# Paged attention with rotary projections, LoRA, long convolution and expert gating

A Trainium2 kernel in raw Bass, and a series of changes to it. Each change is traced through the code, then its result is given.

The kernel handles the batch in two passes of `HALVES`, sixteen sequences each. In each pass TensorE projects the inputs with weight blocks that SP streams through a four-slot ring, and VectorE, GpSimd and ScalarE normalise, rotate and store queries, keys and values. Attention then runs in 128 steps per pass, one per sequence and KV head: TensorE writes scores to PSUM, VectorE adds the mask and takes the minimum, ScalarE exponentiates, and TensorE transposes the probabilities and multiplies by V. K and V pages sit in two buffers chosen by the parity of the sequence, which SP and Pool refill through page numbers read from `table`. Counting semaphores such as `masked`, `s_ready`, `k_free`, `v_free` and `pv_done` order the engines, with thresholds computed from the pass, sequence and head.

## The inputs

The reference program's inputs, by name, type and shape:

~~~text
x: float32 [32, 32, 512]
itok_Bx16_0_63: int32 [32, 16]
itok_B_207_1644: int32 [32]
itok_B_14_62: int32 [32]
L0_cond_Wq: float32 [4096, 512]
L0_cond_Wk: float32 [1024, 512]
L0_cond_Wv: float32 [1024, 512]
L0_cond_Wo: float32 [512, 4096]
L0_cond_q_norm_w: float32 [128]
L0_cond_k_norm_w: float32 [128]
L0_cond_k_cache: float32 [64, 32, 8, 128]
L0_cond_v_cache: float32 [64, 32, 8, 128]
L0_attn_Lambda_ri: float32 [64, 2]
L0_attn_p_ri: float32 [64, 2]
L0_attn_q_ri: float32 [64, 2]
L0_attn_Vc_ri: float32 [64, 64, 2]
L0_attn_Ct_ri: float32 [1, 64, 2]
L0_attn_Bp: float32 [64, 1]
L0_attn_D: float32 [1]
L0_attn_log_step: float32 [1]
L0_cond2_W: float32 [512, 512]
L0_cond2_b: float32 [512]
L0_cond2_lora_A: float32 [64, 512, 16]
L0_cond2_lora_B: float32 [64, 512, 16]
L0_ffn_W: float32 [512, 512]
L0_ffn_b: float32 [512]
L0_ffn_Wq: float32 [256, 512]
L0_ffn_Wk: float32 [256, 512]
L0_ffn_A: float32 [8, 16, 512]
L0_ffn_Bm: float32 [8, 512, 16]
~~~

## The kernel

This version passes the check below. Parts that the changes do not touch are left out, as marked.

~~~python
from contextlib import ExitStack
import numpy as np
import concourse.bass as bass
from concourse import mybir
F32 = mybir.dt.float32
F32R = mybir.dt.float32r
I32 = mybir.dt.int32
ALU = mybir.AluOpType
ACT = mybir.ActivationFunctionType
AX = mybir.AxisListType
ds = bass.ds
P = 128
BATCH, SEQ, HID = 32, 32, 512
D, HQ, HK = 128, 32, 8
PAGES, PSIZE, NPP = 64, 32, 16
LC = NPP * PSIZE
LK = LC + SEQ
HALVES = 2
HB = BATCH // HALVES
HT = HB * SEQ
TILES = HT // P
KC = HID // P
GU = 4
UNITS = HK // GU
SLOTS = 4
NSTATE = 64
RANK, NLORA = 16, 64
EXPERTS, DK = 8, 32
GRP = P // RANK
NGRP = HB // GRP
BLOCKS = 24
PROJ = 12 * TILES
KU = 2 * TILES
NQK = 10 * TILES
LAG = 6
STEPS = HB * HK
QUADS = STEPS // GU
BIG = 1e30
MAGIC = 12582912.0
TWO_PI = 2.0 * np.pi
C1 = 6.28125
C2 = float(np.float32(round((TWO_PI - C1) * 2.0 ** 21) / 2.0 ** 21))
C3 = float(np.float32(TWO_PI - C1 - C2))
PI_LO = 3.14159250
EPS = 1e-6
POOL_PAGES = 12
SCALE = 1.0 / float(np.sqrt(D))
LORA_SCALING = 2.0
CONST_PARTS = [("ident", P), ("iota", LC), ("invf", D // 2), ("seqpos", 1), ("lmask", GRP * SEQ),
               ("opr", 4), ("opi", 4), ("omr", 4), ("omi", 4)]
CONST_AT = {}
_at = 0
for _name, _n in CONST_PARTS:
    CONST_AT[_name] = (_at, _at + _n)
    _at += _n
NCONST = _at
def constants():
    c = np.zeros((P, NCONST), np.float64)
    p = np.arange(P)
    def put(name, a):
        c[:, CONST_AT[name][0]:CONST_AT[name][1]] = a
    put("ident", np.eye(P))
    put("iota", np.arange(LC)[None, :])
    power = (10000.0 ** (np.arange(0, D, 2) / D)).astype(np.float32)
    put("invf", (np.float32(1.0) / power)[None, :])
# ... lines 66 to 73 left out
    turn = TWO_PI * ((freq[:, :, None] * np.arange(HID)[None, None, :]) % HID) / HID
    dft = np.stack([np.cos(turn), -np.sin(turn)], 1) * (2.0 / HID)
    return c.astype(np.float32), np.ascontiguousarray(dft.reshape(P, 2 * 4 * HID), dtype=np.float32)
def build(nc, xT_d, w_d, amat_d, bmT_d, kpages_d, vpages_d, lA_d, lB_d, rows_d, vcT_d, bp_d, dls_d,
          norm_d, bias_d, table_d, lens_d, lens_td, ids_d, const_d, dft_d, out_d):
    kn_d = nc.dram_tensor("k_new", (BATCH, UNITS, D, GU * SEQ), F32, kind="Internal").ap()
    vn_d = nc.dram_tensor("v_new", (BATCH * SEQ, HK * D), F32, kind="Internal").ap()
    kp_t = nc.dram_tensor("conv_kernel", (2 * HID,), F32, kind="Internal")
    kp_d = kp_t.ap()
    with ExitStack() as ctx:
        def sb(name, shape, dt=F32):
            return ctx.enter_context(nc.sbuf_tensor(name, shape, dt))
        def sem(name):
            return ctx.enter_context(nc.semaphore(name))
        PS = ctx.enter_context(nc.psum_tensor("PS", [P, 8 * 512], F32))
        def bank(n):
            return PS[:, 512 * n:512 * (n + 1)]
        KSZ, VSZ = (NPP + 1) * HK * PSIZE, 5 * HK * D
        with nc.sbuf_tensor("qo_parts", [P, HB * HQ * SEQ], F32R) as qo_parts, \
                nc.sbuf_tensor("ring_parts", [P, SLOTS * KC * 512], F32R) as ring_parts, \
                nc.sbuf_tensor("kv_parts", [P, 2 * (KSZ + VSZ)], F32R) as kv_parts:
            pass
        qo = sb("qo", [P, HB * HQ * SEQ])
        ring = sb("ring", [P, SLOTS * KC * 512])
        kv = sb("kv", [P, 2 * (KSZ + VSZ)])
        qs = sb("qs", [P, 2, GU * D])
        prob = sb("prob", [P, 2, LK])
        probT = sb("probT", [P, 2, 5 * P])
        mask = sb("mask", [P, LK])
        junk = sb("junk", [P, 512])
        trig = sb("trig", [P, 2 * HALVES * TILES * D // 2])
        normw = sb("normw", [P, 2, D])
        consts = sb("consts", [P, NCONST])
        bias = sb("bias", [P, 2 * KC])
        lens_i = sb("lens_i", [P, HALVES * TILES], I32)
        lens_bi = sb("lens_bi", [P, BATCH], I32)
        lens_b = sb("lens_b", [P, BATCH])
        table = sb("table", [1, BATCH * NPP], I32)
        ids = sb("ids", [1, BATCH], I32)
        ss = sb("ss", [P, 2, 4 * TILES])
        rstd = sb("rstd", [P, 4, 4 * TILES])
        smin = sb("smin", [P, 8])
        rsum = sb("rsum", [P, 8])
        rinv = sb("rinv", [P, 8])
        small = sb("small", [P, 5, 32])
        def con(name):
            a, b = CONST_AT[name]
            return consts[:, a:b]
        ident = con("ident")
        oT = qo[:, :].rearrange("p (b n t) -> p b n t", b=HB, n=HQ)
        oT_lo = qo_parts[:, :].rearrange("p (b n t) -> p b n t", b=HB, n=HQ)
        def slot_lo(n):
            return ring_parts[:, n * 2048:(n + 1) * 2048].rearrange("p (c n) -> p c n", c=KC)
        def slot(n):
            return ring[:, n * 2048:(n + 1) * 2048].rearrange("p (c n) -> p c n", c=KC)
        def kbuf(u):
            return kv[:, u * KSZ:(u + 1) * KSZ].rearrange("p (j g t) -> p j g t", g=HK, t=PSIZE)
        def vbuf(u):
            at = 2 * KSZ + u * VSZ
            return kv[:, at:at + VSZ].rearrange("p (c n) -> p c n", c=5)
# ... lines 134 to 150 left out
        def part(at, n):
            return qo[:, at:at + n]
# ... lines 153 to 178 left out
        S = part(10240, 32).rearrange("p (r v c) -> p r v c", r=2, v=4)
# ... lines 180 to 186 left out
        angc = part(13824, 512)
        misc_in = sem("misc_in")
        table_in = sem("table_in")
        dft_in = sem("dft_in")
        x_in = sem("x_in")
        w_in = [sem(f"w_in{n}") for n in range(SLOTS)]
# ... lines 193 to 197 left out
        kn_out = [sem(f"kn_out{n}") for n in range(2)]
        vn_out = [sem(f"vn_out{n}") for n in range(2)]
        kp_out = sem("kp_out")
        out_done = sem("out_done")
        rope_ready = sem("rope_ready")
        ang_ready = sem("ang_ready")
        trig_ready = sem("trig_ready")
        bpb_ready = sem("bpb_ready")
        bvec_ready = sem("bvec_ready")
        gain_ready = sem("gain_ready")
        newton = sem("newton")
        mask_ready = sem("mask_ready")
        rinv_ready = sem("rinv_ready")
        gate = sem("gate")
        roots_ready = sem("roots_ready")
        kern_ready = sem("kern_ready")
        krow_ready = sem("krow_ready")
        w_free = sem("w_free")
        xhi_ready = sem("xhi_ready")
# ... lines 217 to 230 left out
        k_free = sem("k_free")
        v_free = sem("v_free")
        q_copied = sem("q_copied")
        s_ready = sem("s_ready")
        masked = sem("masked")
# ... lines 236 to 263 left out
        wh_ready = sem("wh_ready")
        wht_ready = sem("wht_ready")
        wht_read = sem("wht_read")
        o_ready = sem("o_ready")
        out_ready = sem("out_ready")
        half_free = sem("half_free")
        sp_past, pool_past, dve_past = sem("sp_past"), sem("pool_past"), sem("dve_past")
        own = sem("own")
        block = ctx.enter_context(nc.Block())
        NMISC = 8 + 4
        @block.sync
        def _(sp):
            sp.sem_inc(w_free, SLOTS)
            sp.sem_inc(half_free, 1)
            sp.sem_inc(out_ready, KC)
            def load_w(h, n, i=0):
                if n < 4:
                    sp.wait_ge(w_free, h * (BLOCKS // 2) + n + 1)
                elif n < 16:
                    sp.wait_ge(proj_ready, h * PROJ + i * (4 * TILES) + (n - 3) * TILES)
                else:
                    sp.wait_ge(w_free, h * (BLOCKS // 2) + n - 11)
                if n == 20:
                    sp.wait_ge(kp_out, 16)
                    src = bass.AP(kp_t, 1, [[1, P], [P, KC], [1, HID]])
                    sp.dma_start(slot(n % SLOTS), src).then_inc(w_in[n % SLOTS], 16)
                    return
                m = n if n < 20 else n - 1
                src = w_d[ds(i * SLOTS + m, 1), :, :].rearrange("a p n -> (a p) n")
                sp.dma_start(ring[:, (n % SLOTS) * 2048:(n % SLOTS + 1) * 2048], src)\
                    .then_inc(w_in[n % SLOTS], 16)
            def load_x(h):
                sp.dma_start(xA, xT_d[:, h * HT:(h + 1) * HT].rearrange("(c p) t -> p c t", p=P))\
                    .then_inc(x_in, 16)
            load_x(0)
            load_w(0, 0)
            sp.dma_start(table[:, :], table_d).then_inc(table_in, 16)
            sp.dma_start(ids[:, :], ids_d).then_inc(table_in, 16)
            sp.wait_ge(misc_in, 16 * (NMISC + 2))
            load_w(0, 1)
            sp.dma_start(dft.rearrange("p r c n -> p (r c n)"), dft_d).then_inc(dft_in, 16)
            load_w(0, 2)
            load_w(0, 3)
            with sp.Fori(0, HALVES) as h:
                with sp.Fori(0, 2) as i:
                    for n in range(4, 8):
                        load_w(h, n, i)
                for n in range(12, 15):
                    load_w(h, n)
                def load_kv(b, par, first):
                    pages = [sp.value_load(table[0:1, ds(h * (HB * NPP) + b * NPP + j, 1)],
                                           min_val=0, max_val=PAGES - 1) for j in range(NPP)]
                    if not first:
                        sp.wait_ge(k_free, h * HB + b - 1)
                    elif par == 0:
                        sp.wait_ge(rot_ready, NQK * (h + 1))
                        sp.sem_inc(sp_past, 1)
                        for n in range(2):
                            sp.wait_ge(kn_out[n], 8 * KU * (h + 1))
                        sp.sem_inc(sp_past, 1)
                    else:
                        sp.wait_ge(proj_ready, PROJ * (h + 1))
                        sp.sem_inc(sp_past, 1)
                    for j in range(NPP):
                        sp.dma_start(kbuf(par)[:, j, :, :].rearrange("p g t -> p (g t)"),
                                     kpages_d[ds(pages[j], 1), :, :].rearrange("a p n -> (a p) n"))\
                            .then_inc(k_in[par], 16)
                    sp.dma_start(kbuf(par)[:, NPP, :, :].rearrange("p (u g) t -> p u (g t)", u=UNITS),
                                 kn_d[ds(h * HB + b, 1), :, :, :].rearrange("a u p n -> p (a u) n"))\
                        .then_inc(k_in[par], 16)
                    if not first:
                        sp.wait_ge(v_free, h * (HB - 1) + b - 1)
                    elif par == 0:
                        sp.wait_ge(turned, NQK * (h + 1))
                        sp.sem_inc(sp_past, 1)
                        for n in range(2):
                            sp.wait_ge(vn_out[n], 8 * KU * (h + 1))
                        sp.sem_inc(sp_past, 1)
                    sp.dma_start(vbuf(par)[0:SEQ, 4, :], vn_d[ds(h * HT + b * SEQ, SEQ), :])\
                        .then_inc(v_in[par], 16)
                    for j in range(POOL_PAGES, NPP):
                        sp.dma_start(vbuf(par)[32 * (j % 4):32 * (j % 4) + 32, j // 4, :],
                                     vpages_d[ds(pages[j], 1), :, :].rearrange("a p n -> (a p) n"))\
                            .then_inc(v_in[par], 16)
                load_kv(0, 0, True)
                load_kv(1, 1, True)
                load_w(h, 15)
                with sp.Fori(1, HB // 2) as bb:
                    for par in range(2):
                        load_kv(bb * 2 + par, par, False)
                sp.wait_ge(pv_done, STEPS * (h + 1))
                sp.sem_inc(sp_past, 1)
                sp.dma_start(xD, xT_d[:, ds(h * HT, HT)].rearrange("(c p) t -> p c t", p=P))\
                    .then_inc(last_in, 16)
                sp.dma_start(amat.rearrange("p c n -> p (c n)"), amat_d).then_inc(last_in, 16)
                sp.dma_start(bmT, bmT_d).then_inc(last_in, 16)
                for b in range(HB):
                    which = sp.value_load(ids[0:1, ds(h * HB + b, 1)], min_val=0, max_val=NLORA - 1)
                    sp.dma_start(lA[:, b, :, :].rearrange("p c r -> p (c r)"),
                                 lA_d[ds(which, 1), :, :].rearrange("a p n -> (a p) n"))\
# ... lines 364 to 382 left out
        def _(pool):
            with pool.Fori(0, HALVES) as h:
                def lower(n, c, i=0):
                    pool.wait_ge(bhi_ready, h * PROJ + i * (4 * KC) + n * KC + c + 1)
                    pool.sem_inc(pool_past, 1)
                    nc.gpsimd.tensor_tensor(slot_lo(n % SLOTS)[:, c, :], slot(n % SLOTS)[:, c, :],
                                            block_hi[:, (n % 2) * KC + c, :], ALU.subtract)\
                        .then_inc(blo_ready, 1)
                def cosines(n, kind, i=0):
                    at = h * NQK + i * (4 * TILES) + n
                    pool.wait_ge(rope_ready, 8 * h + 8)
                    pool.wait_ge(raw_ready, at + 1)
                    if n >= 8:
                        pool.wait_ge(turned, at - 7)
                    pool.sem_inc(pool_past, 1)
                    m = n % TILES
                    nc.gpsimd.tensor_tensor(
                        rot[:, n % 8, :].rearrange("p (a x) -> p a x", a=4),
                        raw[:, n % 4, :].rearrange("p (a x) -> p a x", a=4),
                        rope[kind][:, 0, m:m + 1, :].to_broadcast([P, 4, D]),
                        ALU.mult).then_inc(cos_ready, 1)
                for n in range(2):
                    for c in range(KC):
                        lower(n, c)
                for n in range(KU):
                    lower(2 + n // TILES, n % TILES)
                    cosines(n, 1)
                with pool.If(h < 1):
                    pool.wait_ge(krow_ready, 3)
                    pool.dma_start(kp_d.rearrange("(a n) -> a n", a=1), krow).then_inc(kp_out, 16)
                with pool.Fori(0, 2) as i:
                    for n in range(4 * TILES):
                        lower(4 + n // TILES, n % TILES, i)
                        cosines(KU + n, 0, i)
                def load_v(b, par, first):
                    pages = [pool.value_load(table[0:1, ds(h * (HB * NPP) + b * NPP + j, 1)],
                                             min_val=0, max_val=PAGES - 1) for j in range(POOL_PAGES)]
                    if not first:
                        pool.wait_ge(v_free, h * (HB - 1) + b - 1)
                    elif par == 0:
                        pool.wait_ge(turned, NQK * (h + 1))
                    else:
                        pool.wait_ge(proj_ready, PROJ * (h + 1))
                        for n in range(2):
                            pool.wait_ge(vn_out[n], 8 * KU * (h + 1))
                    pool.sem_inc(pool_past, 1)
                    for j in range(POOL_PAGES):
                        pool.dma_start(vbuf(par)[32 * (j % 4):32 * (j % 4) + 32, j // 4, :],
                                       vpages_d[ds(pages[j], 1), :, :].rearrange("a p n -> (a p) n"))\
                            .then_inc(vp_in[par], 16)
                pool.wait_ge(table_in, 32)
                load_v(0, 0, True)
                load_v(1, 1, True)
                with pool.Fori(1, HB // 2) as bb:
                    for par in range(2):
                        load_v(bb * 2 + par, par, False)
        @block.scalar
        def _(act):
            loads = [(consts[:, :], const_d), (bias[:, :], bias_d),
# ... lines 442 to 447 left out
            for dst, src in loads:
                act.dma_start(dst, src).then_inc(misc_in, 16)
            act.dma_start(dls, bass.AP(dls_d.tensor, 0, [[0, P], [1, 2]])).then_inc(misc_in, 16)
            act.dma_start(normw[:, :, :].rearrange("p a n -> p (a n)"),
                          bass.AP(norm_d.tensor, 0, [[0, P], [1, 2 * D]])).then_inc(misc_in, 16)
            for r in range(4):
                act.dma_start(lens_i[32 * r:32 * r + 32, :],
                              bass.AP(lens_td.tensor, r * HALVES * TILES, [[0, 32], [1, HALVES * TILES]]))\
                    .then_inc(misc_in, 16)
            with act.Fori(0, HALVES) as h:
                def upper(n, c, i=0):
                    if c == 0:
                        act.wait_ge(w_in[n % SLOTS], h * (16 * BLOCKS // SLOTS) + i * 16 + 16 * (n // SLOTS + 1))
                        if n >= 2:
                            act.wait_ge(proj_ready, h * PROJ + i * (4 * TILES) + (n - 1) * TILES)
                    nc.scalar.activation(block_hi[:, (n % 2) * KC + c, :], slot(n % SLOTS)[:, c, :], ACT.Copy)\
                        .then_inc(bhi_ready, 1)
# ... lines 465 to 492 left out
                def root(blk, i=0):
                    act.wait_ge(var_ready, h * (NQK // 4) + i * 4 + blk + 1)
                    nc.scalar.activation(rstd[:, 1, :], rstd[:, 0, :], ACT.Sqrt).then_inc(root_ready, 1)
# ... lines 496 to 510 left out
                def keep_q(n, i=0):
                    q = n - KU
                    act.wait_ge(turned, h * NQK + i * (4 * TILES) + n + 1)
                    m, blk = q % TILES, q // TILES
                    dst = qo[:, m * 4096:(m + 1) * 4096].rearrange("p (b g x) -> p b g x", b=4, g=HK)
                    dst = dst[:, :, ds(i * 4 + blk, 1), :].rearrange("p b o (a t) -> p b (o a) t", a=4)
                    nc.scalar.activation(dst, bank(4 + n % 2).rearrange("p (a b t) -> p b a t", a=4, b=4),
                                         ACT.Copy).then_inc(turn_read, 1)
# ... lines 519 to 526 left out
                with act.If(h < 1):
                    act.wait_ge(misc_in, 16 * (NMISC + 2))
                    nc.scalar.activation(gain[:, 0:1], dls[:, 1:2], ACT.Exp, scale=-1.0).then_inc(gain_ready, 1)
                    act.wait_ge(ang_ready, 1)
# ... lines 531 to 542 left out
                    def unit(n):
                        upper(4 + n // TILES, n % TILES, i)
                        drain(KU + n, i)
# ... lines 546 to 565 left out
                for n in range(4 * TILES - 2, 4 * TILES):
                    keep_q(KU + n, 1)
                def step(b, g, first):
                    s = h * STEPS + b * HK + g
                    if not (first and g == 0):
                        act.wait_ge(pt_ready, s)
                        if not (first and g < 3):
                            act.wait_ge(pv_done, s - 2)
                        nc.scalar.activation(probT[0:SEQ, (g - 1) % 2, 4 * P:5 * P], PS[0:SEQ, 2560:2688],
                                             ACT.Copy).then_inc(pt_new, 1)
                    if g < HK:
                        act.wait_ge(masked, s + 1)
                        nc.scalar.activation(prob[:, g % 2, :], prob[:, g % 2, :], ACT.Exp, scale=-1.0,
                                             bias=smin[:, g:g + 1], accum_out=rsum[:, g:g + 1])\
                            .then_inc(exp_done, 1)
                    if g % GU == 2 and not (first and g < GU):
                        quad = h * QUADS + b * UNITS + g // GU
                        act.wait_ge(pv_done, quad * GU)
                        u = (g // GU - 1) % 2
                        at = b * (HQ * SEQ) + (g // GU - 1) * GU * D
                        nc.scalar.activation(qo[:, ds(at, GU * D)], bank(6 + u), ACT.Copy).then_inc(ot_read, 1)
                for g in range(HK):
                    step(0, g, True)
# ... lines 589 to 593 left out
                nc.scalar.activation(qo[:, HB * HQ * SEQ - GU * D:HB * HQ * SEQ], bank(7), ACT.Copy)\
                    .then_inc(ot_read, 1)
                act.wait_ge(ot_read, QUADS * (h + 1))
                act.wait_ge(pv_done, STEPS * (h + 1))
                for head in range(HQ):
# ... lines 599 to 624 left out
        def _(pe):
            def transform():
                pe.wait_ge(roots_ready, 1)
                for c in range(4):
                    for r in range(2):
                        mm = nc.tensor.matmul(PS[0:1, 3584:4096], S[:, r, 0, c:c + 1], dft[:, r, c, :],
                                              start=(c == 0 and r == 0), stop=(c == 3 and r == 1))
                mm.then_inc(kern_ready, 1)
            with pe.Fori(0, HALVES) as h:
                def turn(n, i=0):
                    at = h * NQK + i * (4 * TILES) + n
                    pe.wait_ge(scaled, at + 1)
                    if n >= 2:
                        pe.wait_ge(turn_read, at - 1)
                    for a in range(4):
                        mm = nc.tensor.transpose(bank(4 + n % 2)[:, a * P:(a + 1) * P],
                                                 rot[:, n % 8, a * D:(a + 1) * D], ident)
                    mm.then_inc(turned, 1)
                def whole_block(n, i=0, after=None):
# ... lines 644 to 646 left out
                    for m in range(TILES):
# ... lines 648 to 665 left out
                        mm.then_inc(proj_ready, 1)
                        if after is not None and after + m >= 0:
                            turn(after + m, i)
                pe.wait_ge(out_ready, KC * (h + 1))
                whole_block(0)
                with pe.If(h < 1):
                    pe.wait_ge(misc_in, 16 * (NMISC + 2))
                    pe.wait_ge(bpb_ready, 1)
                    nc.tensor.matmul(bank(7)[:, 0:P], bpB, vcT, start=True, stop=True).then_inc(bvec_ready, 1)
                whole_block(1)
                whole_block(2, after=TILES - LAG)
                with pe.If(h < 1):
                    transform()
                with pe.Fori(0, 2) as i:
                    for blk in range(4):
                        whole_block(3 + blk, i, after=KU + blk * TILES - LAG)
                whole_block(11, after=NQK - LAG)
                turn(NQK - 2)
                turn(NQK - 1)
                pe.wait_ge(proj_read, PROJ * (h + 1))
                pe.wait_ge(turn_read, NQK * (h + 1))
                def scores(b, par, g, first):
                    s = h * STEPS + b * HK + g
                    u, a = g // GU, g % GU
                    if g == 0:
                        pe.wait_ge(k_in[par], h * (136 * HB) + (b - par) * 136 + 272)
                    if a == 0:
                        pe.wait_ge(q_copied, h * (QUADS + 1) + b * UNITS + u + 1)
                    if not (first and g < 2):
                        pe.wait_ge(masked, s - 1)
                    at = 1024 * (g % 2)
                    mm = nc.tensor.matmul(PS[:, at:at + 512], qs[:, u, a * D:(a + 1) * D],
                                          kbuf(par)[:, 0:NPP, g, :], start=True, stop=True)
                    if g == 2 and not first:
                        mm.then_inc(v_free, 1)
                    mm = nc.tensor.matmul(PS[:, at + 512:at + LK], qs[:, u, a * D:(a + 1) * D],
                                          kbuf(par)[:, NPP, g, :], start=True, stop=True)
                    mm.then_inc(s_ready, 1)
                def turn_probs(b, g, first):
                    s = h * STEPS + b * HK + g
                    pe.wait_ge(p_ready, s + 1)
                    if not (first and g < 1):
                        pe.wait_ge(pt_main, s)
                        pe.wait_ge(pt_new, s)
                    for c in range(4):
                        mm = nc.tensor.transpose(PS[:, 2048 + c * P:2048 + (c + 1) * P],
                                                 prob[:, g % 2, c * P:(c + 1) * P], ident)
                        if c == 0 and g == HK - 2:
                            mm.then_inc(k_free, 1)
                    nc.tensor.transpose(PS[0:SEQ, 2560:2688], prob[:, g % 2, LC:LK], ident)\
                        .then_inc(pt_ready, 1)
                def values(b, par, g, first):
                    s = h * STEPS + b * HK + g
                    gg = g % HK
                    u, a = gg // GU, gg % GU
                    bpar = par if g >= 0 else 1 - par
                    if gg == 0:
                        n_sp, n_pool = 16 * (NPP + 1 - POOL_PAGES), 16 * POOL_PAGES
                        pe.wait_ge(v_in[par], h * (n_sp * HB // 2) + (b - par) * (n_sp // 2) + n_sp)
                        pe.wait_ge(vp_in[par], h * (n_pool * HB // 2) + (b - par) * (n_pool // 2) + n_pool)
                    if a == 0 and not (first and g < 2 * GU):
                        pe.wait_ge(ot_read, h * QUADS + b * UNITS + u - 1)
                    pe.wait_ge(pt_main, s + 1)
                    pe.wait_ge(pt_new, s + 1)
# ... lines 730 to 733 left out
                    nc.tensor.matmul(PS[:, at:at + D], vbuf(bpar)[0:SEQ, 4, gg * D:(gg + 1) * D],
                                     probT[0:SEQ, g % 2, 4 * P:5 * P], start=False, stop=True)\
                        .then_inc(pv_done, 1)
                def attend(b, par, first):
                    for g in range(HK):
                        scores(b, par, g, first)
                        if not (first and g < 1):
                            turn_probs(b, g - 1, first)
                        if not (first and g < 2):
                            values(b, par, g - 2, first)
# ... lines 744 to 750 left out
                values(HB - 1, 1, HK - 1, False)
                pe.wait_ge(ot_read, QUADS * (h + 1))
                for head in range(HQ):
                    n, a = head // 4, head % 4
# ... lines 755 to 829 left out
                for o in range(KC):
                    for c in range(KC):
                        mm = nc.tensor.matmul(bank(o), slot(3)[:, c, o * P:(o + 1) * P], zT[:, c, :],
                                              start=(c == 0), stop=False)
                mm.then_inc(w_free, 1)
                pe.wait_ge(wh_ready, h + 1)
# ... lines 836 to 839 left out
                for o in range(KC):
                    nc.tensor.matmul(bank(o), bmT[:, o * P:(o + 1) * P], whT, start=False, stop=True)\
                        .then_inc(o_ready, 1)
        @block.vector
        def _(dve):
            V = nc.vector
            count = [0]
            def link(ins):
                count[0] += 1
                ins.then_inc(own, 1)
                dve.wait_ge(own, count[0])
            def prologue():
                dve.wait_ge(misc_in, 16 * (NMISC + 2))
                link(V.tensor_copy(pos, lens_i[:, :]))
                link(V.tensor_copy(lens_b[:, :], lens_bi[:, :]))
                link(V.memset(mask[:, LC:LK], 0.0))
                link(V.tensor_scalar(pos, pos, con("seqpos"), None, ALU.add))
                a3 = ang.rearrange("p (m f) -> p m f", m=HALVES * TILES)
                link(V.tensor_tensor(a3, pos.unsqueeze(2).to_broadcast([P, HALVES * TILES, D // 2]),
                                     con("invf").unsqueeze(1).to_broadcast([P, HALVES * TILES, D // 2]), ALU.mult))
                link(V.tensor_scalar(angn, ang, 1.0 / TWO_PI, MAGIC, ALU.mult, ALU.add))
                link(V.tensor_scalar(angn, angn, MAGIC, None, ALU.subtract))
                for part_ in (C1, C2, C3):
                    link(V.scalar_tensor_tensor(ang, angn, -part_, ang, ALU.mult, ALU.add))
                link(V.tensor_scalar(angs, ang, -PI_LO, PI_LO, ALU.max, ALU.min))
# ... lines 865 to 871 left out
                link(V.tensor_scalar(gain[:, 1:2], gain[:, 0:1], 2.0, None, ALU.mult))
                link(V.tensor_scalar(gm[:, 0, :], con("omr"), gain[:, 1:2], None, ALU.mult))
                link(V.tensor_scalar(gm[:, 1, :], con("omi"), gain[:, 1:2], None, ALU.mult))
                def row(v):
                    return svec[:, v, :].unsqueeze(1).to_broadcast([P, 4, NSTATE])
                def col(a):
                    return a.unsqueeze(2).to_broadcast([P, 4, NSTATE])
                link(V.tensor_tensor(dd[:, 0], row(0), col(con("opr")), ALU.mult))
                link(V.tensor_tensor(den, row(1), col(con("opi")), ALU.mult))
                link(V.tensor_tensor(dd[:, 0], dd[:, 0], den, ALU.subtract))
                link(V.tensor_tensor(dd[:, 0], col(gm[:, 0, :]), dd[:, 0], ALU.subtract))
# ... lines 883 to 895 left out
                def xs(v):
                    return svec[:, v:v + 2, :].unsqueeze(2).to_broadcast([P, 2, 2, NSTATE])
                def ys(v):
                    return svec[:, v:v + 2, :].unsqueeze(1).to_broadcast([P, 2, 2, NSTATE])
# ... lines 900 to 906 left out
                def vb(r):
                    return vv[:, r].unsqueeze(2).to_broadcast([P, 4, 4, NSTATE])
                def ib(r):
                    return inv[:, r].unsqueeze(1).to_broadcast([P, 4, 4, NSTATE])
# ... lines 911 to 918 left out
                def cmul(o, a, b):
                    link(V.tensor_tensor(cx[:, o], a[0], b[0], ALU.mult))
                    link(V.tensor_tensor(cx[:, 22], a[1], b[1], ALU.mult))
                    link(V.tensor_tensor(cx[:, o], cx[:, o], cx[:, 22], ALU.subtract))
                    link(V.tensor_tensor(cx[:, o + 1], a[0], b[1], ALU.mult))
                    link(V.tensor_tensor(cx[:, 22], a[1], b[0], ALU.mult))
                    link(V.tensor_tensor(cx[:, o + 1], cx[:, o + 1], cx[:, 22], ALU.add))
                def c2(o):
                    return (cx[:, o], cx[:, o + 1])
                def sv(v):
                    return (S[:, 0, v], S[:, 1, v])
# ... lines 930 to 942 left out
                link(V.tensor_tensor(S[:, 1, 0], S[:, 1, 0], cx[:, 11], ALU.subtract))
                dve.wait_ge(dft_in, 16)
                dve.sem_inc(roots_ready, 1)
            sin3 = trig[:, 0:512].rearrange("p (m f) -> p m f", m=HALVES * TILES)
            cos3 = trig[:, 512:1024].rearrange("p (m f) -> p m f", m=HALVES * TILES)
            H2 = D // 2
            with dve.Fori(0, HALVES) as h:
# ... lines 950 to 956 left out
                def wn(kind, lo):
                    return normw[:, kind, lo:lo + H2].unsqueeze(1).to_broadcast([P, TILES, H2])
# ... lines 959 to 1008 left out
                for blk in range(2):
                    for m in range(TILES):
                        unit(blk * TILES + m, 1, m)
                    norms(blk)
                with dve.If(h < 1):
                    dve.wait_ge(kern_ready, 1)
                    V.memset(krow[:, 0:HID], 0.0).then_inc(krow_ready, 1)
                    V.tensor_copy(krow[:, HID:2 * HID], PS[0:1, 3584:4096]).then_inc(krow_ready, 1)
                    dve.wait_ge(krow_ready, 2)
                    V.tensor_scalar(krow[:, HID:HID + 1], krow[:, HID:HID + 1], dls[0:1, 0:1], None, ALU.add)\
                        .then_inc(krow_ready, 1)
                with dve.Fori(0, 2) as i:
                    for blk in range(2, 6):
                        for m in range(TILES):
                            unit(blk * TILES + m, 0, m, i)
                        norms(blk, i)
                def copy_q(b, u):
                    V.tensor_copy(qs[:, u, :], qo[:, ds(b * (HQ * SEQ) + u * GU * D, GU * D)])\
                        .then_inc(q_copied, 1)
                dve.wait_ge(turn_read, NQK * (h + 1))
                V.tensor_copy(qs[:, 0, :], qo[:, 0:GU * D]).then_inc(q_copied, 1)
                def step(b, g, first):
                    s = h * STEPS + b * HK + g
                    if g < HK:
                        if g == 0:
                            if not first:
                                dve.wait_ge(masked, s)
                            V.tensor_scalar(mask[:, 0:LC], con("iota"), lens_b[:, ds(h * HB + b, 1)], BIG,
                                            ALU.is_ge, ALU.mult).then_inc(mask_ready, 1)
                            dve.wait_ge(mask_ready, h * HB + b + 1)
                        dve.wait_ge(s_ready, s + 1)
                        if not (first and g < 2):
                            dve.wait_ge(pt_ready, s - 1)
                        if first and g == 0:
                            dve.wait_ge(turned, NQK * (h + 1))
                        dve.sem_inc(dve_past, 1)
                        at = 1024 * (g % 2)
                        V.tensor_tensor_reduce(prob[:, g % 2, :], PS[:, at:at + LK], mask[:, :], 1.0, 3.0e38,
                                               ALU.add, ALU.min, smin[:, g:g + 1]).then_inc(masked, 1)
                        if g % GU == 0:
                            copy_q(b if g == 0 else (b + 1) % HB, 1 - g // GU)
                    if not (first and g == 0):
                        dve.wait_ge(pt_ready, s)
                        if not (first and g < 3):
                            dve.wait_ge(pv_done, s - 2)
                        V.tensor_copy(probT[:, (g - 1) % 2, 0:4 * P], PS[:, 2048:2560]).then_inc(pt_main, 1)
                    if g < HK:
                        dve.wait_ge(exp_done, s + 1)
                        V.reciprocal(rinv[:, g:g + 1], rsum[:, g:g + 1]).then_inc(rinv_ready, 1)
                        dve.wait_ge(rinv_ready, s + 1)
                        V.tensor_scalar(prob[:, g % 2, :], prob[:, g % 2, :], rinv[:, g:g + 1], None, ALU.mult)\
                            .then_inc(p_ready, 1)
                for g in range(HK):
                    step(0, g, True)
                with dve.Fori(1, HB) as b:
                    for g in range(HK):
                        step(b, g, False)
                step(HB - 1, HK, False)
                for head in range(HQ):
                    n, a = head // 4, head % 4
                    w, o = slot(n % SLOTS)[:, a, :], oT[:, :, head, :]
                    dve.wait_ge(whi_ready, h * HQ + head + 1)
                    V.tensor_tensor(slot_lo(n % SLOTS)[:, a, :], w, whi[:, a, :], ALU.subtract).then_inc(wlo_ready, 1)
                    dve.wait_ge(ohi_ready, h * HQ + head + 1)
                    V.tensor_tensor(oT_lo[:, :, head, :], o, ohi[:, a, :].rearrange("p (b t) -> p b t", b=HB),
                                    ALU.subtract).then_inc(olo_ready, 1)
                for c in (1, 0):
# ... lines 1076 to 1086 left out
                V.tensor_tensor(inter.rearrange("p (r n) -> p r n", r=NGRP),
                                bank(0).rearrange("p (r n) -> p r n", r=NGRP),
                                con("lmask").unsqueeze(1).to_broadcast([P, NGRP, GRP * SEQ]), ALU.mult)\
                    .then_inc(interm, 1)
                for m in range(TILES):
                    dve.wait_ge(q_read, 4 * h + m + 1)
                    V.tensor_tensor(prod[:, m, :], PS[:, 2816 + (m % 2) * 512:3072 + (m % 2) * 512],
                                    qf[:, m, :], ALU.mult).then_inc(prod_ready, 1)
                dve.wait_ge(prod_ready, 4 * h + 4)
                base = h * 5
                me = small[:, 0, :].rearrange("p (m e) -> p m e", m=TILES)
                def bc(a):
                    return a.unsqueeze(2).to_broadcast([P, TILES, EXPERTS])
# ... lines 1100 to 1124 left out
def kernel(**inputs):
# ... lines 1126 to 1128 left out
    def chunked(w):
        return w.T.reshape(-1, P, w.shape[0]).transpose(1, 0, 2)
    def blocks(w):
        return np.stack([chunked(w[n:n + 512]).reshape(P, -1) for n in range(0, w.shape[0], 512)])
# ... lines 1133 to 1166 left out
    for name, v in arrays.items():
        v = np.ascontiguousarray(v)
        feed[f"in_{name}"] = v
        args.append(nc.dram_tensor(f"in_{name}", v.shape, mybir.dt.from_np(v.dtype),
                                   kind="ExternalInput").ap())
    out = nc.dram_tensor("out", (HID, BATCH * SEQ), F32, kind="ExternalOutput").ap()
# ... lines 1173 to 1176 left out
~~~

## The check

Each version is built for the chip and then run in the instruction-level simulator with its race detector on. The run must end, and the outputs must be finite and agree with the reference within bounds. A version can fail by a data race (a PSUM bank conflict among them), a semaphore race, a deadlock, NaN or inf, wrong values, a read of memory that it has not written, or a refusal by the build. The simulator fills memory that was never written with NaN and refuses most reads of bytes that still belong to an earlier tile.

## Change 1, to the kernel above

~~~diff
--- before.py
+++ after.py
@@ -46,6 +46,8 @@
 POOL_PAGES = 12
 SCALE = 1.0 / float(np.sqrt(D))
 LORA_SCALING = 2.0
+IN_RANGE = "the block table names pages of the cache"
+SPLIT = 9
 CONST_PARTS = [("ident", P), ("iota", LC), ("invf", D // 2), ("seqpos", 1), ("lmask", GRP * SEQ),
                ("opr", 4), ("opi", 4), ("omr", 4), ("omi", 4)]
 CONST_AT = {}
@@ -99,7 +101,7 @@
         qs = sb("qs", [P, 2, GU * D])
         prob = sb("prob", [P, 2, LK])
         probT = sb("probT", [P, 2, 5 * P])
-        mask = sb("mask", [P, LK])
+        mask = sb("mask", [P, 2, LK])
         junk = sb("junk", [P, 512])
         trig = sb("trig", [P, 2 * HALVES * TILES * D // 2])
         normw = sb("normw", [P, 2, D])
@@ -311,8 +313,9 @@
                 for n in range(12, 15):
                     load_w(h, n)
                 def load_kv(b, par, first):
-                    pages = [sp.value_load(table[0:1, ds(h * (HB * NPP) + b * NPP + j, 1)],
-                                           min_val=0, max_val=PAGES - 1) for j in range(NPP)]
+                    _, pages = nc.values_load_multi_w_load_instructions(
+                        table[0:1, ds(h * (HB * NPP) + b * NPP, NPP)], engines=(mybir.EngineType.SP,),
+                        min_val=0, max_val=PAGES - 1, skip_runtime_bounds_check_because=IN_RANGE)
                     if not first:
                         sp.wait_ge(k_free, h * HB + b - 1)
                     elif par == 0:
@@ -689,17 +692,17 @@
                     u, a = g // GU, g % GU
                     if g == 0:
                         pe.wait_ge(k_in[par], h * (136 * HB) + (b - par) * 136 + 272)
-                    if a == 0:
-                        pe.wait_ge(q_copied, h * (QUADS + 1) + b * UNITS + u + 1)
+                    if first and a == 0:
+                        pe.wait_ge(q_copied, h * (QUADS + 1) + u + 1)
                     if not (first and g < 2):
                         pe.wait_ge(masked, s - 1)
-                    at = 1024 * (g % 2)
-                    mm = nc.tensor.matmul(PS[:, at:at + 512], qs[:, u, a * D:(a + 1) * D],
-                                          kbuf(par)[:, 0:NPP, g, :], start=True, stop=True)
+                    at = 1024 * (g % 2) + 512 - SPLIT * PSIZE
+                    mm = nc.tensor.matmul(PS[:, at:at + SPLIT * PSIZE], qs[:, u, a * D:(a + 1) * D],
+                                          kbuf(par)[:, 0:SPLIT, g, :], start=True, stop=True)
                     if g == 2 and not first:
                         mm.then_inc(v_free, 1)
-                    mm = nc.tensor.matmul(PS[:, at + 512:at + LK], qs[:, u, a * D:(a + 1) * D],
-                                          kbuf(par)[:, NPP, g, :], start=True, stop=True)
+                    mm = nc.tensor.matmul(PS[:, at + SPLIT * PSIZE:at + LK], qs[:, u, a * D:(a + 1) * D],
+                                          kbuf(par)[:, SPLIT:NPP + 1, g, :], start=True, stop=True)
                     mm.then_inc(s_ready, 1)
                 def turn_probs(b, g, first):
                     s = h * STEPS + b * HK + g
@@ -852,7 +855,7 @@
                 dve.wait_ge(misc_in, 16 * (NMISC + 2))
                 link(V.tensor_copy(pos, lens_i[:, :]))
                 link(V.tensor_copy(lens_b[:, :], lens_bi[:, :]))
-                link(V.memset(mask[:, LC:LK], 0.0))
+                link(V.memset(mask[:, :, LC:LK], 0.0))
                 link(V.tensor_scalar(pos, pos, con("seqpos"), None, ALU.add))
                 a3 = ang.rearrange("p (m f) -> p m f", m=HALVES * TILES)
                 link(V.tensor_tensor(a3, pos.unsqueeze(2).to_broadcast([P, HALVES * TILES, D // 2]),
@@ -1027,26 +1030,29 @@
                         .then_inc(q_copied, 1)
                 dve.wait_ge(turn_read, NQK * (h + 1))
                 V.tensor_copy(qs[:, 0, :], qo[:, 0:GU * D]).then_inc(q_copied, 1)
-                def step(b, g, first):
+                def mask_of(b, par):
+                    V.tensor_scalar(mask[:, par, 0:LC], con("iota"), lens_b[:, ds(h * HB + b, 1)], BIG,
+                                    ALU.is_ge, ALU.mult).then_inc(mask_ready, 1)
+                def step(b, par, g, first):
                     s = h * STEPS + b * HK + g
                     if g < HK:
                         if g == 0:
-                            if not first:
-                                dve.wait_ge(masked, s)
-                            V.tensor_scalar(mask[:, 0:LC], con("iota"), lens_b[:, ds(h * HB + b, 1)], BIG,
-                                            ALU.is_ge, ALU.mult).then_inc(mask_ready, 1)
-                            dve.wait_ge(mask_ready, h * HB + b + 1)
+                            dve.wait_ge(mask_ready, h * (HB + 1) + b + 1)
                         dve.wait_ge(s_ready, s + 1)
                         if not (first and g < 2):
                             dve.wait_ge(pt_ready, s - 1)
                         if first and g == 0:
                             dve.wait_ge(turned, NQK * (h + 1))
                         dve.sem_inc(dve_past, 1)
-                        at = 1024 * (g % 2)
-                        V.tensor_tensor_reduce(prob[:, g % 2, :], PS[:, at:at + LK], mask[:, :], 1.0, 3.0e38,
+                        at = 1024 * (g % 2) + 512 - SPLIT * PSIZE
+                        V.tensor_tensor_reduce(prob[:, g % 2, :], PS[:, at:at + LK], mask[:, par, :], 1.0, 3.0e38,
                                                ALU.add, ALU.min, smin[:, g:g + 1]).then_inc(masked, 1)
                         if g % GU == 0:
                             copy_q(b if g == 0 else (b + 1) % HB, 1 - g // GU)
+                        if g == 5:
+                            if not first:
+                                dve.wait_ge(masked, s - g)
+                            mask_of((b + 1) % HB, 1 - par)
                     if not (first and g == 0):
                         dve.wait_ge(pt_ready, s)
                         if not (first and g < 3):
@@ -1058,12 +1064,16 @@
                         dve.wait_ge(rinv_ready, s + 1)
                         V.tensor_scalar(prob[:, g % 2, :], prob[:, g % 2, :], rinv[:, g:g + 1], None, ALU.mult)\
                             .then_inc(p_ready, 1)
+                mask_of(0, 0)
                 for g in range(HK):
-                    step(0, g, True)
-                with dve.Fori(1, HB) as b:
-                    for g in range(HK):
-                        step(b, g, False)
-                step(HB - 1, HK, False)
+                    step(0, 0, g, True)
+                for g in range(HK):
+                    step(1, 1, g, False)
+                with dve.Fori(1, HB // 2) as bb:
+                    for par in range(2):
+                        for g in range(HK):
+                            step(bb * 2 + par, par, g, False)
+                step(HB - 1, 1, HK, False)
                 for head in range(HQ):
                     n, a = head // 4, head % 4
                     w, o = slot(n % SLOTS)[:, a, :], oT[:, :, head, :]
~~~

Page indices on SP are loaded together, `mask` gets a second buffer built one batch ahead, the score matmuls split at page `SPLIT`, and `scores` waits on `q_copied` only for the first batch. Two things are to be checked: whether each `copy_q` into `qs` is ordered before the `scores` matmuls that read it, and whether each `mask` half is rewritten only after its last reader.

In step (b, 0) `copy_q` fills `qs[:, 1]` for batch b, in step (b, 4) `qs[:, 0]` for batch b + 1. Batch 0 waits on `q_copied`, which rises 33 times per pass, `QUADS + 1`. Later batches have `pe.wait_ge(masked, s - 1)`, the reduce of step s - 2: (b, 2) before `qs[:, 1]` is read, (b - 1, 6) before `qs[:, 0]`. On VectorE's in-order queue the copy stands ahead of the reduce whose increment is waited for. Each `copy_q` follows `dve.wait_ge(s_ready, s + 1)`, past the last matmul on the old contents.

`mask_of` runs at `g == 5` and writes `mask[:, 1 - par, 0:LC]`. The last readers there are batch b - 1's eight reduces, and `dve.wait_ge(masked, s - g)` asks for h * 128 + 8b, which counts them all. Batch 0 and the `mask_of(0, 0)` that opens each pass lack that wait, but before the second pass step (15, 7) has waited on `exp_done`, which ACT raises only after `masked` counts that reduce. `mask_ready` rises 17 times per pass, matching `h * (HB + 1) + b + 1`.

Verdict: it passes the check.

Result: the version passed the check.

## Change 2, on top of change 1

~~~diff
--- before.py
+++ after.py
@@ -313,9 +313,8 @@
                 for n in range(12, 15):
                     load_w(h, n)
                 def load_kv(b, par, first):
-                    _, pages = nc.values_load_multi_w_load_instructions(
-                        table[0:1, ds(h * (HB * NPP) + b * NPP, NPP)], engines=(mybir.EngineType.SP,),
-                        min_val=0, max_val=PAGES - 1, skip_runtime_bounds_check_because=IN_RANGE)
+                    pages = [sp.value_load(table[0:1, ds(h * (HB * NPP) + b * NPP + j, 1)],
+                                           min_val=0, max_val=PAGES - 1) for j in range(NPP)]
                     if not first:
                         sp.wait_ge(k_free, h * HB + b - 1)
                     elif par == 0:
@@ -335,7 +334,7 @@
                                  kn_d[ds(h * HB + b, 1), :, :, :].rearrange("a u p n -> p (a u) n"))\
                         .then_inc(k_in[par], 16)
                     if not first:
-                        sp.wait_ge(v_free, h * (HB - 1) + b - 1)
+                        sp.wait_ge(v_free, h * HB + b - 1)
                     elif par == 0:
                         sp.wait_ge(turned, NQK * (h + 1))
                         sp.sem_inc(sp_past, 1)
@@ -418,8 +417,10 @@
                         lower(4 + n // TILES, n % TILES, i)
                         cosines(KU + n, 0, i)
                 def load_v(b, par, first):
-                    pages = [pool.value_load(table[0:1, ds(h * (HB * NPP) + b * NPP + j, 1)],
-                                             min_val=0, max_val=PAGES - 1) for j in range(POOL_PAGES)]
+                    _, pages = nc.values_load_multi_w_load_instructions(
+                        table[0:1, ds(h * (HB * NPP) + b * NPP, POOL_PAGES)],
+                        engines=(mybir.EngineType.Pool,), min_val=0, max_val=PAGES - 1,
+                        skip_runtime_bounds_check_because=IN_RANGE)
                     if not first:
                         pool.wait_ge(v_free, h * (HB - 1) + b - 1)
                     elif par == 0:
~~~

SP returns to one `value_load` per page, Pool loads its page indices together, and SP's `v_free` threshold in `load_kv` counts `HB` per half instead of `HB - 1`. Two things are to be checked: whether PE can raise `v_free` to the new threshold before `values` needs the V rows SP still holds back, and whether Pool's `pages` match the table entries `load_v` needs.

`scores` raises `v_free` at g = 2 of every batch but the first, 15 times per pass. SP's threshold `h * HB + b - 1` is b - 1 in the first pass, which batch b - 1 posts. In the second it is 15 + b, which batch b itself posts; the largest, 30, is the final increment.

In `attend`, `scores(b, par, 2)` comes before `values(b, par, 0)`, the first call to wait on `v_in[par]` for batch b. The only `values` calls that `attend` makes for batch b ahead of `scores(b, par, 2)` are those at g = -2 and -1, which read batch b - 1's `vbuf(1 - par)`. `scores(b, par, 2)` needs K of batch b, whose loads `load_kv` issues before the `v_free` wait, and the reduce of (b, 0), which needs scores and mask but no V. So PE posts the count while SP waits.

Pool's view covers `POOL_PAGES` columns from `h * (HB * NPP) + b * NPP`, so `pages[j]` is entry j for j from 0 to 11. `pool.wait_ge(table_in, 32)` precedes the first load, after both 16-count transfers.

Verdict: it passes the check.

Result: the version passed the check.

## Change 3, on top of change 1

~~~diff
--- before.py
+++ after.py
@@ -206,6 +206,7 @@
         trig_ready = sem("trig_ready")
         bpb_ready = sem("bpb_ready")
         bvec_ready = sem("bvec_ready")
+        bvec_copied = sem("bvec_copied")
         gain_ready = sem("gain_ready")
         newton = sem("newton")
         mask_ready = sem("mask_ready")
@@ -272,7 +273,7 @@
         sp_past, pool_past, dve_past = sem("sp_past"), sem("pool_past"), sem("dve_past")
         own = sem("own")
         block = ctx.enter_context(nc.Block())
-        NMISC = 8 + 4
+        NMISC = 3 + 2 + 4
         @block.sync
         def _(sp):
             sp.sem_inc(w_free, SLOTS)
@@ -301,9 +302,8 @@
             load_w(0, 0)
             sp.dma_start(table[:, :], table_d).then_inc(table_in, 16)
             sp.dma_start(ids[:, :], ids_d).then_inc(table_in, 16)
-            sp.wait_ge(misc_in, 16 * (NMISC + 2))
+            sp.wait_ge(misc_in, 16 * NMISC)
             load_w(0, 1)
-            sp.dma_start(dft.rearrange("p r c n -> p (r c n)"), dft_d).then_inc(dft_in, 16)
             load_w(0, 2)
             load_w(0, 3)
             with sp.Fori(0, HALVES) as h:
@@ -418,8 +418,10 @@
                         lower(4 + n // TILES, n % TILES, i)
                         cosines(KU + n, 0, i)
                 def load_v(b, par, first):
-                    pages = [pool.value_load(table[0:1, ds(h * (HB * NPP) + b * NPP + j, 1)],
-                                             min_val=0, max_val=PAGES - 1) for j in range(POOL_PAGES)]
+                    _, pages = nc.values_load_multi_w_load_instructions(
+                        table[0:1, ds(h * (HB * NPP) + b * NPP, POOL_PAGES)],
+                        engines=(mybir.EngineType.Pool,), min_val=0, max_val=PAGES - 1,
+                        skip_runtime_bounds_check_because=IN_RANGE)
                     if not first:
                         pool.wait_ge(v_free, h * (HB - 1) + b - 1)
                     elif par == 0:
~~~

`NMISC` becomes 9, SP waits on `misc_in` for `16 * NMISC` and no longer loads `dft`, `bvec_copied` is declared, and Pool loads its page indices together. Two things are to be checked: whether every wait on `misc_in` covers all transfers whose data is then read, and whether `dft` is filled and `dft_in` reaches 16 before the vector engine and `transform` rely on them.

ACT issues the printed transfers that raise `misc_in`, 16 each. The version it starts from waits for 16 * (8 + 4 + 2) = 224, fourteen transfers, and no ACT line changes. With `NMISC = 3 + 2 + 4`, `sp.wait_ge(misc_in, 16 * NMISC)` asks for 144, nine transfers. All fourteen can be in flight together, and the Trainium skill (DMA: Bandwidth & Descriptors) states that completion is not FIFO per issuing engine. The first nine issued can meet the wait, and so can the last nine: it names no definite set, which is a semaphore race.

The printed SP lines read none of that data. The wait in `prologue` is worse: it now asks for 176 and then reads `lens_i` with three transfers possibly open. The count passes 144 first.

The diff also removes the transfer that fills `dft` and raises `dft_in`, and adds none, while `dve.wait_ge(dft_in, 16)` still stands before `roots_ready` and `transform`. That wait lies deep in `prologue`, behind its `misc_in` wait, so SP's race is met earlier.

Verdict: it fails with a semaphore race.

Result: the version failed with a semaphore race.

~~~text
SemaphoreRace: SP (I-61) waits for semaphore $100 misc_in >= 144, which can be met by Activation (I-1938) (incremented it to 16), Activation (I-1939) (incremented it to 32), Activation (I-1940) (incremented it to 48), Activation (I-1941) (incremented it to 64), Activation (I-1942) (incremented it to 80), Activation (I-1943) (incremented it to 96), Activation (I-1944) (incremented it to 112), Activation (I-1945) (incremented it to 128), Activation (I-1946) (incremented it to 144) and also by Activation (I-1943) (incremented it to 96), Activation (I-1944) (incremented it to 112), Activation (I-1945) (incremented it to 128), Activation (I-1946) (incremented it to 144), Activation (I-1947) (incremented it to 160), Activation (I-1948) (incremented it to 176), Activation (I-1949) (incremented it to 192), Activation (I-1950) (incremented it to 208), Activation (I-1951) (incremented it to 224): on hardware the wait may pass after either.
~~~
